# A change to a kernel

A Trainium2 kernel in raw Bass. Each change is traced through the code before it is run; then its result is given, and at the end why.

## The inputs

From the reference program:

~~~python
kernel_name = 'mk_xattn_ffn_d1_seqx_r4_7cec41'
~~~

The reference program's inputs, by name, type and shape:

~~~text
x: float32 [32, 256, 256]
ctx_1024: float32 [32, 77, 256]
mask_BxS2_bk0: bool [32, 77]
L0_xattn_ln_x_g: float32 [256]
L0_xattn_ln_x_b: float32 [256]
L0_xattn_ln_l_g: float32 [256]
L0_xattn_ln_l_b: float32 [256]
L0_xattn_q_gamma: float32 [64]
L0_xattn_k_gamma: float32 [64]
L0_xattn_W_q: float32 [256, 256]
L0_xattn_W_kv: float32 [256, 512]
L0_xattn_W_out: float32 [256, 256]
L0_xattn_b_out: float32 [256]
L0_ffn_gate_weight: float32 [8, 256]
L0_ffn_gate_bias: float32 [8]
L0_ffn_up_weights: float32 [8, 128, 256]
L0_ffn_down_weights: float32 [8, 256, 128]
L0_ffn_shared_up_weight: float32 [512, 256]
L0_ffn_shared_down_weight: float32 [256, 512]
~~~

## The kernel

This version passes the check below. Parts that the changes do not touch are left out, as marked.

~~~python
from contextlib import ExitStack
import concourse.bass as bass
from concourse import mybir
F32 = mybir.dt.float32
F32R = mybir.dt.float32r
U8 = mybir.dt.uint8
ALU = mybir.AluOpType
ACT = mybir.ActivationFunctionType
AX_X = mybir.AxisListType.X
LN_EPS = 1e-5
RMS_EPS = 1e-8
MASKED = 3.0e38
ROUTED_SCALE = 2.5
DMA = 16
def build(nc, x, ctx_in, mask, g_x, b_x, g_l, b_l, q_gamma, k_gamma, w_q, w_kv, w_out, b_out,
          gate_t, gate_bias, up_t, down_t, out):
    B, S, D = x.shape
    C = ctx_in.shape[1]
    P = 128
    DH = q_gamma.shape[0]
    H = D // DH
    T = S // P
    FT = D // P
    KEYS = S + C
    CH = 3
    KC = KEYS // CH
    KPAD = KEYS + KEYS % 2
    E = gate_t.shape[1]
# ... lines 29 to 36 left out
    with ExitStack() as stack:
        def sb(name, shape, dt=F32):
            return stack.enter_context(nc.sbuf_tensor(name, shape, dt))
        def sem(name):
            return stack.enter_context(nc.semaphore(name))
        ident = sb("ident", [P, P])
        head_sel = sb("head_sel", [P, 2])
        lower = sb("lower", [P, E, E])
# ... lines 45 to 50 left out
        bout_row = sb("bout_row", [P, D])
        gbias = sb("gbias", [P, E])
        w_stage = sb("w_stage", [P, FT, 4 * D])
        up_stage = sb("up_stage", [P, FT, F * P])
        down_stage = sb("down_stage", [P, F, D])
        gate_stage = sb("gate_stage", [P, FT, E])
# ... lines 57 to 63 stand in the diff
        mask_row = sb("mask_row", [P, KEYS])
        x_res = sb("x_res", [P, T, D])
        stats1 = sb("stats1", [P, T + 1, 6])
        mv1 = sb("mv1", [P, T + 1, 2])
        var1 = sb("var1", [P, T + 1])
        rstd1 = sb("rstd1", [P, T + 1])
        x_hat = sb("x_hat", [P, T, D])
        c_hat = sb("c_hat", [C, D])
        ln_t = sb("ln_t", [P, FT, KEYS])
        ln_hi, ln_lo = sb("ln_hi", [P, FT, KEYS], F32R), sb("ln_lo", [P, FT, KEYS], F32R)
# ... lines 74 to 80 left out
        k_scale = sb("k_scale", [KC, CH * H])
        k_rms = sb("k_rms", [KC, CH, D])
# ... lines 83 to 91 left out
        probs_t = sb("probs_t", [KC, PT_RING, CH * P])
        attn = sb("attn", [P, U, DH])
        at_hi, at_lo = sb("at_hi", [P, FT, S], F32R), sb("at_lo", [P, FT, S], F32R)
        x1 = sb("x1", [P, T, D])
        stats2 = sb("stats2", [P, T, 6])
        mv2 = sb("mv2", [P, T, 2])
        var2 = sb("var2", [P, T])
# ... lines 99 to 104 stand in the diff
        biased = sb("biased", [P, T, E])
        pair_hi = sb("pair_hi", [P, T * G, 2])
        pair_lo = sb("pair_lo", [P, T * G, 2])
        top1 = sb("top1", [P, T * G])
# ... lines 109 to 113 left out
        in_group = sb("in_group", [P, T, E])
        above = sb("above", [P, T, E, E])
        tied = sb("tied", [P, T, E, E])
        tied_low = sb("tied_low", [P, T, E, E])
# ... lines 118 to 131 left out
        attn_ps = stack.enter_context(nc.psum_tensor("attn_ps", [P, 4, 512], F32))
        up_ps = stack.enter_context(nc.psum_tensor("up_ps", [P, 2, 512], F32))
        down_ps = stack.enter_context(nc.psum_tensor("down_ps", [P, 2, 512], F32))
        weights_in, up_in, down_in = sem("weights_in"), sem("up_in"), sem("down_in")
        vectors_in = sem("vectors_in")
        x_loaded, c_loaded, mask_loaded = sem("x_loaded"), sem("c_loaded"), sem("mask_loaded")
        stored = sem("stored")
        consts, zeroed = sem("consts"), sem("zeroed")
        w_hi_done, w_lo_done = sem("w_hi_done"), sem("w_lo_done")
        gamma_done, head_sel_done = sem("gamma_done"), sem("head_sel_done")
        lnt_ps, q_ps, kv_ps, qn_ps, kt_ps = sem("lnt_ps"), sem("q_ps"), sem("kv_ps"), sem("qn_ps"), sem("kt_ps")
        score_ps, pt_ps, pv_ps = sem("score_ps"), sem("pt_ps"), sem("pv_ps")
        at_ps, out_ps, x2t_ps, logit_ps = sem("at_ps"), sem("out_ps"), sem("x2t_ps"), sem("logit_ps")
        up_done, down_done = sem("up_done"), sem("down_done")
        ln_full_done = sem("ln_full_done")
        q_hi_done, q_sq_done = sem("q_hi_done"), sem("q_sq_done")
        k_sq_done, v_done, k_hi_done = sem("k_sq_done"), sem("v_done"), sem("k_hi_done")
        prob_done, pt_done = sem("prob_done"), sem("pt_done")
        at_hi_done, x2_hi_done, exp_neg_done = sem("at_hi_done"), sem("x2_hi_done"), sem("exp_neg_done")
        relu_done, relu2_done = sem("relu_done"), sem("relu2_done")
        ln1_step, var1_done, x_hat_done, mask_done = sem("ln1_step"), sem("var1_done"), sem("x_hat_done"), sem("mask_done")
        ln_hi_done, q_lo_done, q_norm_done = sem("ln_hi_done"), sem("q_lo_done"), sem("q_norm_done")
        k_sum_done, k_norm_done, k_rms_done, k_lo_done = sem("k_sum_done"), sem("k_norm_done"), sem("k_rms_done"), sem("k_lo_done")
# ... lines 155 to 164 stand in the diff
        block = stack.enter_context(nc.Block())
        def steps(eng, step):
            step(0, False, True)
            step(1, True, True)
# ... lines 169 to 172 left out
        def _(sp):
# ... lines 174 to 181 left out
            def store(b):
                sp.wait_ge(acc_done, b * ACC + ACC)
                sp.dma_start(out[b].rearrange("(t p) d -> p t d", p=P), acc[:]).then_inc(stored, DMA)
            load(0, True)
            sp.dma_start(w_stage[:, :, 0:D], w_q.rearrange("(k p) n -> p k n", p=P)).then_inc(weights_in, DMA)
            sp.dma_start(w_stage[:, :, D:3 * D], w_kv.rearrange("(k p) n -> p k n", p=P)).then_inc(weights_in, DMA)
            sp.dma_start(w_stage[:, :, 3 * D:4 * D], w_out.rearrange("(k p) n -> p k n", p=P)).then_inc(weights_in, DMA)
            sp.dma_start(gate_stage[:], gate_t.rearrange("(k p) n -> p k n", p=P)).then_inc(weights_in, DMA)
# ... lines 190 to 201 left out
        def _(pe):
            def split_product(out_ap, stationary, moving, first, last):
                (s_hi, s_lo), (m_hi, m_lo) = stationary, moving
                nc.tensor.matmul(out_ap, s_hi, m_hi, start=first, stop=False)
                nc.tensor.matmul(out_ap, s_hi, m_lo, start=False, stop=False)
                return nc.tensor.matmul(out_ap, s_lo, m_hi, start=False, stop=last)
            def transpose_ln(b, experts):
# ... lines 209 to 212 left out
                for ft in range(FT):
                    if experts:
                        pe.wait_ge(relu_done, (b - 2) * PAIRS + PAIRS - 1 + ft)
                    for t in range(T):
                        nc.tensor.transpose(up_ps[:, ft, t * P:(t + 1) * P], x_hat[:, t, ft * P:(ft + 1) * P], ident[:])
                    nc.tensor.transpose(up_ps[:, ft, S:KEYS], c_hat[:, ft * P:(ft + 1) * P],
                                        ident[0:C, 0:C]).then_inc(lnt_ps, 1)
            def project_q(b):
                for ft in range(FT):
                    for k in range(FT):
                        cols = slice(ft * P, (ft + 1) * P)
                        last = split_product(up_ps[:, 0, ft * S:(ft + 1) * S],
                                             (w_hi[:, k, cols], w_lo[:, k, cols]),
                                             (ln_hi[:, k, 0:S], ln_lo[:, k, 0:S]), k == 0, k == FT - 1)
# ... lines 227 to 234 stand in the diff
                for k in range(FT):
                    last = split_product(attn_ps[0:KC, c, :], (ln_hi[:, k, rows], ln_lo[:, k, rows]),
                                         (w_hi[:, k, D:3 * D], w_lo[:, k, D:3 * D]), k == 0, k == FT - 1)
                last.then_inc(kv_ps, 1)
            def sum_q_squares(b, first):
                pe.wait_ge(q_sq_done, b + 1)
                if first:
                    pe.wait_ge(head_sel_done, 1)
                for t in range(T):
                    for ft in range(FT):
                        last = nc.tensor.matmul(up_ps[:, 1, t * H + 2 * ft:t * H + 2 * ft + 2],
# ... lines 246 to 258 stand in the diff
                    pe.wait_ge(k_hi_done, b * FT + u + 1)
                    pe.wait_ge(k_lo_done, b * FT + u + 1)
                elif u >= 3:
                    pe.wait_ge(masked_done, b * U + u - 2)
                ft, rows = h // 2, slice((h % 2) * DH, (h % 2 + 1) * DH)
                cols = slice(t * P, (t + 1) * P)
                split_product(attn_ps[:, u % 3, 0:KPAD], (q_hi[rows, ft, cols], q_lo[rows, ft, cols]),
                              (k_hi[rows, ft, :], k_lo[rows, ft, :]), True, True).then_inc(score_ps, 1)
            def transpose_probs(b, u):
# ... lines 268 to 272 left out
                for c in range(CH):
                    last = nc.tensor.transpose(attn_ps[0:KC, (u + 2) % 3, c * P:(c + 1) * P],
                                               probs[:, u, c * KC:(c + 1) * KC], ident[:])
                last.then_inc(pt_ps, 1)
            def probs_times_v(b, u, first):
# ... lines 278 to 284 stand in the diff
                    last = nc.tensor.matmul(attn_ps[:, 3, u * DH:(u + 1) * DH],
                                            probs_t[:, u % PT_RING, c * P:(c + 1) * P],
                                            v_sb[:, c, h * DH:(h + 1) * DH], start=(c == 0), stop=(c == CH - 1))
                last.then_inc(pv_ps, 1)
# ... lines 289 to 295 stand in the diff
                    for ft in range(FT):
                        last = nc.tensor.transpose(up_ps[:, 1, ft * S + t * P:ft * S + (t + 1) * P],
                                                   attn[:, t * H + 2 * ft:t * H + 2 * ft + 2, :], ident[:])
                last.then_inc(at_ps, 1)
            def project_out(b):
                pe.wait_ge(at_hi_done, b + 1)
                pe.wait_ge(at_lo_done, b + 1)
                for t in range(T):
                    for k in range(FT):
                        cols = slice(t * P, (t + 1) * P)
                        last = split_product(attn_ps[:, 3, t * D:(t + 1) * D], (at_hi[:, k, cols], at_lo[:, k, cols]),
                                             (w_hi[:, k, 3 * D:4 * D], w_lo[:, k, 3 * D:4 * D]), k == 0, k == FT - 1)
                last.then_inc(out_ps, 1)
            def transpose_x2(b):
                pe.wait_ge(x2_hat_done, b + 1)
                for t in range(T):
                    for ft in range(FT):
                        last = nc.tensor.transpose(attn_ps[:, 3, ft * S + t * P:ft * S + (t + 1) * P],
                                                   x2_hat[:, t, ft * P:(ft + 1) * P], ident[:])
                last.then_inc(x2t_ps, 1)
            def router(b):
                pe.wait_ge(x2_hi_done, b + 1)
# ... lines 318 to 326 stand in the diff
                    pe.wait_ge(w_lo_done, 3)
                if p == 0:
                    pe.wait_ge(x2_hi_done, b + 1)
                    pe.wait_ge(x2_lo_done, b + 1)
                    if following:
                        pe.wait_ge(q_lo_done, b + 2)
                if p == 1 and following:
# ... lines 334 to 336 left out
                for j in range(2):
                    for k in range(FT):
                        cols = slice((2 * p + j) * P, (2 * p + j + 1) * P)
                        last = split_product(up_ps[:, p % 2, j * S:(j + 1) * S], (up_hi[:, k, cols], up_lo[:, k, cols]),
                                             (x2_hi[:, k, :], x2_lo[:, k, :]), k == 0, k == FT - 1)
                last.then_inc(up_done, 1)
            def hidden(f, t):
                cols = slice((f % 2) * S + t * P, (f % 2) * S + (t + 1) * P)
                slot = (f // 2) % HID_RING
                return hid_hi[:, slot, cols], hid_lo[:, slot, cols]
            def down_shared(b, t, first):
                if t == 0:
                    pe.wait_ge(hid_hi_done, b * PAIRS + SP_PAIRS)
                    pe.wait_ge(hid_lo_done, b * PAIRS + SP_PAIRS)
                    if not first:
                        pe.wait_ge(acc_done, b * ACC)
                for f in range(FS):
                    last = split_product(down_ps[:, 0, t * D:(t + 1) * D], hidden(f, t),
                                         (down_hi[:, f, :], down_lo[:, f, :]), f == 0, f == FS - 1)
                if t == T - 1:
                    last.then_inc(down_done, 1)
            def down_expert(b, e, first):
                f = FS + e
                pe.wait_ge(hid_hi_done, b * PAIRS + f // 2 + 1)
                pe.wait_ge(hid_lo_done, b * PAIRS + f // 2 + 1)
                if e > 0:
                    pe.wait_ge(acc_done, b * ACC + 2 * e - 1)
                elif not first:
                    pe.wait_ge(acc_done, b * ACC - 2)
                for t in range(T):
                    last = split_product(down_ps[:, (e + 1) % 2, t * D:(t + 1) * D], hidden(f, t),
                                         (down_hi[:, f, :], down_lo[:, f, :]), True, True)
                last.then_inc(down_done, 1)
            def step(b, experts, following):
                first = isinstance(b, int) and b == 0
                f, f_first = (b - 1, isinstance(b, int) and b == 1)
                def ffn(what, n):
                    if experts:
                        if what == "up":
                            up(f, n, f_first)
                        elif what == "shared":
                            down_shared(f, n, f_first)
                        else:
                            down_expert(f, n, f_first)
# ... lines 381 to 389 stand in the diff
                scores(b, 2)
                scores(b, 3)
                ffn("shared", 0)
                scores(b, 4)
                scores(b, 5)
                ffn("shared", 1)
# ... lines 396 to 398 left out
                ffn("up", 3)
                transpose_probs(b, 1)
                probs_times_v(b, 0, first)
                ffn("down", 0)
# ... lines 403 to 407 left out
                ffn("down", 1)
                transpose_probs(b, 4)
                probs_times_v(b, 3, first)
                ffn("down", 2)
                transpose_probs(b, 5)
                ffn("up", 5)
                probs_times_v(b, 4, first)
                ffn("down", 3)
                if following:
                    transpose_ln(b + 1, experts)
                probs_times_v(b, 5, first)
# ... lines 419 to 425 stand in the diff
                    project_kv(b + 1, 1)
# ... lines 427 to 432 stand in the diff
                    project_q(b + 1)
                ffn("down", 6)
                ffn("down", 7)
                transpose_x2(b)
# ... lines 437 to 444 left out
            up(B - 1, 0, False, False)
# ... lines 446 to 450 left out
            up(B - 1, 3, False)
            down_expert(B - 1, 0, False)
            down_expert(B - 1, 1, False)
            up(B - 1, 4, False)
            down_expert(B - 1, 2, False)
            down_expert(B - 1, 3, False)
            up(B - 1, 5, False)
            for e in range(4, E):
                down_expert(B - 1, e, False)
        @block.scalar
        def _(act):
            def split_hi(n, dst, src):
# ... lines 463 to 476 stand in the diff
                    act.wait_ge(score_ps, b * U)
                    act.wait_ge(qn_ps, b)
                qv = up_ps[:, 0, :].rearrange("p (f s) -> p f s", f=FT)
                nc.scalar.activation(q_hi[:], qv, ACT.Copy).then_inc(q_hi_done, 1)
                nc.scalar.activation(q_sq[:], qv, ACT.Square).then_inc(q_sq_done, 1)
            def k_squares(b, part, first):
                act.wait_ge(kv_ps, b * CH + 2 + part)
                if not first:
                    act.wait_ge(k_sum_done, b * 2)
                nc.scalar.activation(k_sq[:, PARTS[part], :], attn_ps[0:KC, PARTS[part], 0:D],
                                     ACT.Square).then_inc(k_sq_done, 1)
            def v_out(b, first):
                if not first:
                    act.wait_ge(pv_ps, b * U)
                nc.scalar.activation(v_sb[:], attn_ps[0:KC, 0:CH, D:2 * D], ACT.Copy).then_inc(v_done, 1)
            def k_high(b, first):
                for ft in range(FT):
                    act.wait_ge(kt_ps, b * FT + ft + 1)
                    if not first:
                        act.wait_ge(score_ps, b * U)
                    nc.scalar.activation(k_hi[:, ft, 0:KEYS], attn_ps[:, ft, 0:KEYS], ACT.Copy,
                                         scale=gam_qk[:]).then_inc(k_hi_done, 1)
            def softmax(b, u, first):
                act.wait_ge(neg_max_done, b * T + u // H + 1)
                if not first:
                    act.wait_ge(pt_ps, b * U - U + u + 1)
                    act.wait_ge(row_inv_done, b)
                nc.scalar.activation(probs[:, u, :], masked[:, u, :], ACT.Exp, bias=neg_max[:, u:u + 1],
                                     scale=q_scale[:, u:u + 1], accum_out=row_sum[:, u:u + 1]).then_inc(prob_done, 1)
            def pt_out(b, u, first):
                act.wait_ge(pt_ps, b * U + u + 1)
                if not first or u >= PT_RING:
                    act.wait_ge(pv_ps, b * U + u + 1 - PT_RING)
                nc.scalar.activation(probs_t[:, u % PT_RING, :], attn_ps[0:KC, (u + 2) % 3, 0:CH * P],
                                     ACT.Copy).then_inc(pt_done, 1)
            def attn_high(b, first):
# ... lines 513 to 515 left out
                nc.scalar.activation(at_hi[:], up_ps[:, 1, :].rearrange("p (f s) -> p f s", f=FT),
                                     ACT.Copy).then_inc(at_hi_done, 1)
            def x2_high(b, first):
                act.wait_ge(x2t_ps, b + 1)
                if not first:
                    act.wait_ge(up_done, b * PAIRS)
# ... lines 522 to 532 stand in the diff
                act.wait_ge(relu_done, b * PAIRS + p + 1)
                if not first or p >= 2:
                    act.wait_ge(hid_hi_done, b * PAIRS + p - 1)
                    act.wait_ge(hid_lo_done, b * PAIRS + p - 1)
                nc.scalar.activation(relu2[:, p % 2, :], relu_sb[:, p % 2, :], ACT.Square).then_inc(relu2_done, 1)
            def step(b, experts, following):
                first = isinstance(b, int) and b == 0
                f, f_first = b - 1, isinstance(b, int) and b == 1
                ffn = (lambda p: hidden(f, p, f_first)) if experts else (lambda p: None)
                if first:
                    act.wait_ge(up_in, DMA)
# ... lines 544 to 566 stand in the diff
                ffn(5)
                if following:
                    ln_full(b + 1, False)
                pt_out(b, 6, first)
                pt_out(b, 7, first)
                attn_high(b, first)
                if following:
                    k_squares(b + 1, 0, False)
                    k_squares(b + 1, 1, False)
                    v_out(b + 1, False)
# ... lines 577 to 583 stand in the diff
            k_squares(0, 0, True)
            k_squares(0, 1, True)
            v_out(0, True)
            q_out(0, True)
            steps(act, step)
            hidden(B - 1, 0, False)
            router_exp(B - 1, False)
# ... lines 591 to 593 left out
        def _(dve):
            def carry():
                nc.vector.memset(carrier[:], 0.0)
            def layer_norm1(b, first):
# ... lines 598 to 607 left out
                nc.vector.tensor_scalar(mask_row[:, S:KEYS], mask_in[:], -1.0, MASKED, ALU.add, ALU.mult).then_inc(mask_done, 1)
                if first:
                    dve.wait_ge(zeroed, 1)
                for t in range(T + 1):
                    rows = P if t < T else C
                    nc.vector.bn_aggr(mv1[0:rows, t, :], stats1[0:rows, t, :]).then_inc(ln1_step, 1)
# ... lines 614 to 616 left out
                nc.vector.tensor_scalar(var1[:, 0:T], mv1[:, 0:T, 1], 1.0 + LN_EPS, LN_EPS * LN_EPS, ALU.mult, ALU.add)
                nc.vector.tensor_scalar(var1[0:C, T:T + 1], mv1[0:C, T, 1:2], LN_EPS, None, ALU.add).then_inc(var1_done, 1)
            def normalize1(b, first):
                dve.wait_ge(rstd1_done, b + 1)
                if not first:
                    dve.wait_ge(lnt_ps, b * FT)
                for t in range(T):
                    nc.vector.tensor_scalar(x_hat[:, t, :], x_in[:, t, :], mv1[:, t, 0:1], rstd1[:, t:t + 1],
                                            ALU.subtract, ALU.mult)
# ... lines 626 to 635 stand in the diff
                nc.vector.tensor_tensor(q_lo[:], up_ps[:, 0, :].rearrange("p (f s) -> p f s", f=FT), q_hi[:],
                                        ALU.subtract).then_inc(q_lo_done, 1)
            def q_norms(b, first):
                dve.wait_ge(qn_ps, b + 1)
                if not first:
                    dve.wait_ge(q_scale_done, b)
                nc.vector.tensor_scalar(q_norm[:], up_ps[:, 1, 0:U], DH * RMS_EPS * RMS_EPS, None,
                                        ALU.max).then_inc(q_norm_done, 1)
            def k_norms(b, part, first):
                cs = PARTS[part]
                cols = slice(cs.start * H, cs.stop * H)
                dve.wait_ge(k_sq_done, b * 2 + part + 1)
                nc.vector.tensor_reduce(k_sum[:, cols], k_sq[:, cs, :].rearrange("p c (h d) -> p (c h) d", d=DH), AX_X,
                                        ALU.add).then_inc(k_sum_done, 1)
                dve.wait_ge(k_sum_done, b * 2 + part + 1)
                if not first:
# ... lines 652 to 668 stand in the diff
                                               k_hi[:, ft, 0:KEYS], ALU.mult, ALU.subtract).then_inc(k_lo_done, 1)
            def mask_scores(b, u, first):
                if u % 2 == 0:
                    dve.wait_ge(score_ps, b * U + u + 2)
# ... lines 673 to 677 left out
                nc.vector.tensor_tensor_reduce(masked[:, u, :], attn_ps[:, u % 3, 0:KEYS], mask_row[:], 1.0, -MASKED,
                                               ALU.add, ALU.max, row_max[:, u:u + 1]).then_inc(masked_done, 1)
            def negate_max(b, t):
                cols = slice(t * H, (t + 1) * H)
                dve.wait_ge(masked_done, b * U + (t + 1) * H)
                dve.wait_ge(q_scale_done, b + 1)
                nc.vector.scalar_tensor_tensor(neg_max[:, cols], row_max[:, cols], -1.0, q_scale[:, cols],
                                               ALU.mult, ALU.mult).then_inc(neg_max_done, 1)
# ... lines 686 to 688 left out
            def attn_out(b, first):
# ... lines 690 to 693 left out
                nc.vector.tensor_tensor(attn[:], attn_ps[:, 3, :].rearrange("p (u d) -> p u d", d=DH),
                                        row_inv[:].unsqueeze(2).to_broadcast([P, U, DH]), ALU.mult).then_inc(attn_done, 1)
            def attn_low(b):
                dve.wait_ge(at_hi_done, b + 1)
                nc.vector.tensor_tensor(at_lo[:], up_ps[:, 1, :].rearrange("p (f s) -> p f s", f=FT), at_hi[:],
                                        ALU.subtract).then_inc(at_lo_done, 1)
            def layer_norm2(b, first):
# ... lines 701 to 703 left out
                nc.vector.tensor_tensor(x1[:], attn_ps[:, 3, :].rearrange("p (t d) -> p t d", d=D), x_res[:],
                                        ALU.add).then_inc(x1_done, 1)
# ... lines 706 to 715 left out
                nc.vector.tensor_scalar(var2[:], mv2[:, :, 1], LN_EPS, None, ALU.add).then_inc(var2_done, 1)
            def normalize2(b, first):
# ... lines 718 to 720 left out
                for t in range(T):
                    last = nc.vector.tensor_scalar(x2_hat[:, t, :], x1[:, t, :], mv2[:, t, 0:1], rstd2[:, t:t + 1],
                                                   ALU.subtract, ALU.mult)
                last.then_inc(x2_hat_done, 1)
            def x2_low(b):
                dve.wait_ge(x2_hi_done, b + 1)
                nc.vector.tensor_tensor(x2_lo[:], attn_ps[:, 3, :].rearrange("p (f s) -> p f s", f=FT), x2_hi[:],
                                        ALU.subtract).then_inc(x2_lo_done, 1)
            def route(b, *levels):
                for level in levels:
                    route_level(b, level)
            def route_level(b, level):
                upto = (0, 1, 2, 3, 5, 8, 9, 10, 12, 13, 15, 16, 17, 18, 19, 20, 21, 22, 23)
# ... lines 734 to 744 stand in the diff
                elif level == 3:
                    nc.vector.tensor_tensor(biased[:], score[:], gbias[:].unsqueeze(1).to_broadcast([P, T, E]),
                                            ALU.add).then_inc(router_step, 1)
                elif level == 4:
                    nc.vector.tensor_tensor(pair_hi[:], quad[:, :, :, 0], quad[:, :, :, 1], ALU.max).then_inc(router_step, 1)
                    nc.vector.tensor_tensor(pair_lo[:], quad[:, :, :, 0], quad[:, :, :, 1], ALU.min).then_inc(router_step, 1)
                elif level == 5:
                    nc.vector.tensor_tensor(top1[:], pair_hi[:, :, 0], pair_hi[:, :, 1], ALU.max).then_inc(router_step, 1)
                    nc.vector.tensor_tensor(mid_a[:], pair_hi[:, :, 0], pair_hi[:, :, 1], ALU.min).then_inc(router_step, 1)
                    nc.vector.tensor_tensor(mid_b[:], pair_lo[:, :, 0], pair_lo[:, :, 1], ALU.max).then_inc(router_step, 1)
                elif level == 6:
                    nc.vector.tensor_tensor(top2[:], mid_a[:], mid_b[:], ALU.max).then_inc(router_step, 1)
                elif level == 7:
                    nc.vector.tensor_tensor(group_sum[:].rearrange("p t g -> p (t g)"), top1[:], top2[:],
                                            ALU.add).then_inc(router_step, 1)
                elif level == 8:
                    nc.vector.tensor_tensor(group_sel[:, :, 0], group_sum[:, :, 0], group_sum[:, :, 1],
                                            ALU.is_ge).then_inc(router_step, 1)
                    nc.vector.tensor_tensor(group_sel[:, :, 1], group_sum[:, :, 0], group_sum[:, :, 1],
                                            ALU.is_lt).then_inc(router_step, 1)
                elif level == 9:
                    nc.vector.tensor_tensor(in_group[:].rearrange("p t (g q) -> p (t g) q", g=G),
                                            biased[:].rearrange("p t (g q) -> p (t g) q", g=G),
                                            group_sel[:].rearrange("p t g -> p (t g)").unsqueeze(2)
                                            .to_broadcast([P, T * G, E // G]), ALU.mult).then_inc(router_step, 1)
                elif level == 10:
                    nc.vector.tensor_tensor(above[:], other, own, ALU.is_gt).then_inc(router_step, 1)
                    nc.vector.tensor_tensor(tied[:], other, own, ALU.is_equal).then_inc(router_step, 1)
# ... lines 773 to 792 left out
            def hidden_high(b, p, first):
                dve.wait_ge(relu2_done, b * PAIRS + p + 1)
                used = {0: -4, 1: -2, 2: 0, 3: 1, 4: 1, 5: 3}[p]
                if p >= HID_RING or not first:
                    dve.wait_ge(down_done, b * (E + 1) + used)
                nc.vector.tensor_copy(hid_hi[:, p % HID_RING, :], relu2[:, p % 2, :]).then_inc(hid_hi_done, 1)
            def add_shared(b, first):
                dve.wait_ge(down_done, b * (E + 1) + 1)
                if not first:
                    dve.wait_ge(stored, b * DMA)
                nc.vector.tensor_tensor(acc[:], down_ps[:, 0, :].rearrange("p (t d) -> p t d", d=D), x1[:],
                                        ALU.add).then_inc(acc_done, 1)
            def add_expert(b, e):
                dve.wait_ge(down_done, b * (E + 1) + e + 2)
                if e == 0:
                    dve.wait_ge(router_step, b * ROUTER_STEPS + ROUTER_STEPS)
                for t in range(T):
                    dve.wait_ge(acc_done, b * ACC + (2 * e + t if e else 1))
                    nc.vector.scalar_tensor_tensor(acc[:, t, :], down_ps[:, (e + 1) % 2, t * D:(t + 1) * D],
                                                   route_w[:, t, e:e + 1], acc[:, t, :], ALU.mult,
                                                   ALU.add).then_inc(acc_done, 1)
            def split_lo(dst, src, hi):
                nc.vector.tensor_tensor(dst, src, hi, ALU.subtract).then_inc(w_lo_done, 1)
            def step(b, experts, following):
                first = isinstance(b, int) and b == 0
                f, f_first = b - 1, isinstance(b, int) and b == 1
                def high(p):
                    if experts:
                        hidden_high(f, p, f_first)
                def add(e):
                    if experts:
                        add_expert(f, e)
# ... lines 825 to 835 stand in the diff
                    dve.wait_ge(w_hi_done, 3)
# ... lines 837 to 845 stand in the diff
                negate_max(b, 0)
                routing(8)
                high(2)
                routing(9, 10)
                mask_scores(b, 4, first)
                mask_scores(b, 5, first)
                routing(11, 12)
                if experts:
                    add_shared(f, f_first)
                routing(13)
# ... lines 856 to 862 left out
                routing(17)
                high(3)
                routing(18)
                add(0)
                if following:
                    normalize1(b + 1, False)
                add(1)
                high(4)
                add(2)
                high(5)
                add(3)
                if following:
# ... lines 875 to 895 stand in the diff
                    last = nc.vector.memset(head_sel[h * DH:(h + 1) * DH, block_head:block_head + 1], float(h == block_head))
            last.then_inc(head_sel_done, 1)
            layer_norm1(0, True)
            dve.wait_ge(vectors_in, 10 * DMA)
# ... lines 900 to 918 stand in the diff
            add_shared(f, False)
            hidden_high(f, 3, False)
            add_expert(f, 0)
            add_expert(f, 1)
# ... lines 923 to 926 left out
            for e in range(4, E):
                add_expert(f, e)
        @block.gpsimd
        def _(pool):
            def inverse_root(dst, src, done):
                nc.gpsimd.tensor_tensor(dst, src, minus_half[0:src.shape[0], 0:src.shape[1]], ALU.pow).then_inc(done, 1)
            def rstd_first(b, first):
                pool.wait_ge(var1_done, b + 1)
                if not first:
# ... lines 936 to 943 stand in the diff
                    pool.wait_ge(x1_done, b)
                nc.gpsimd.tensor_tensor(x_res[:], x_in[:], bout_row[:].unsqueeze(1).to_broadcast([P, T, D]),
                                        ALU.add).then_inc(x_res_done, 1)
# ... lines 947 to 951 left out
            def k_scales(b, part, first):
                cols = slice(PARTS[part].start * H, PARTS[part].stop * H)
                pool.wait_ge(k_norm_done, b * 2 + part + 1)
                if not first:
                    pool.wait_ge(k_rms_done, b * CH)
# ... lines 957 to 962 left out
            def hidden_low(b, p):
                pool.wait_ge(hid_hi_done, b * PAIRS + p + 1)
                nc.gpsimd.tensor_tensor(hid_lo[:, p % HID_RING, :], relu2[:, p % 2, :], hid_hi[:, p % HID_RING, :],
                                        ALU.subtract).then_inc(hid_lo_done, 1)
# ... lines 967 to 987 left out
            for h in range(2):
                rows = slice(h * DH, (h + 1) * DH)
# ... lines 990 to 1016 left out
def kernel(x, ctx_1024, mask_BxS2_bk0, L0_xattn_ln_x_g, L0_xattn_ln_x_b, L0_xattn_ln_l_g, L0_xattn_ln_l_b,
# ... lines 1018 to 1024 left out
    up, down = np.asarray(L0_ffn_up_weights), np.asarray(L0_ffn_down_weights)
    experts, inner, dim = up.shape
# ... lines 1027 to 1043 left out
~~~

## The check

Each version is built for the chip and then run in the instruction-level simulator with its race detector on. The run must end, and the outputs must be finite and agree with the reference within bounds. A version can fail by a data race, a semaphore race, a deadlock, NaN or inf, wrong values, a read of memory that it has not written, or a refusal by the build. The simulator fills memory that was never written with NaN and refuses most reads of bytes that still belong to an earlier tile.

## Change 1, to the kernel above

~~~diff
--- before.py
+++ after.py
@@ -57,7 +57,7 @@
         w_hi, w_lo = sb("w_hi", [P, FT, 4 * D], F32R), sb("w_lo", [P, FT, 4 * D], F32R)
         up_hi, up_lo = sb("up_hi", [P, FT, F * P], F32R), sb("up_lo", [P, FT, F * P], F32R)
         down_hi, down_lo = sb("down_hi", [P, F, D], F32R), sb("down_lo", [P, F, D], F32R)
-        gate_hi, gate_lo = sb("gate_hi", [P, FT, E], F32R), sb("gate_lo", [P, FT, E], F32R)
+        gate_parts = sb("gate_parts", [P, FT, 2 * E], F32R)
         x_in = sb("x_in", [P, T, D])
         c_in = sb("c_in", [C, D])
         mask_in = sb("mask_in", [P, C], U8)
@@ -99,6 +99,7 @@
         rstd2 = sb("rstd2", [P, T])
         x2_hat = sb("x2_hat", [P, T, D])
         x2_hi, x2_lo = sb("x2_hi", [P, FT, S], F32R), sb("x2_lo", [P, FT, S], F32R)
+        logits = sb("logits", [P, T, E])
         exp_neg = sb("exp_neg", [P, T, E])
         sig_den = sb("sig_den", [P, T, E])
         score = sb("score", [P, T, E])
@@ -155,10 +156,12 @@
         masked_done, neg_max_done = sem("masked_done"), sem("neg_max_done")
         row_inv_done, attn_done, at_lo_done, x1_done = sem("row_inv_done"), sem("attn_done"), sem("at_lo_done"), sem("x1_done")
         ln2_step, var2_done, x2_hat_done, x2_lo_done = sem("ln2_step"), sem("var2_done"), sem("x2_hat_done"), sem("x2_lo_done")
-        router_step, hid_hi_done, acc_done = sem("router_step"), sem("hid_hi_done"), sem("acc_done")
+        logits_done, router_step = sem("logits_done"), sem("router_step")
+        hid_hi_done, acc_done = sem("hid_hi_done"), sem("acc_done")
         rstd1_done, ln_lo_done, x_res_done = sem("rstd1_done"), sem("ln_lo_done"), sem("x_res_done")
         q_scale_done, k_scale_done, rstd2_done, hid_lo_done = sem("q_scale_done"), sem("k_scale_done"), sem("rstd2_done"), sem("hid_lo_done")
         PARTS = (slice(1, 3), slice(0, 1))
+        K_ORDER = (1, 0, 2)
         LN1_STEPS = 2 * (T + 1)
         LN2_STEPS = 2 * T
         ROUTER_STEPS = 23
@@ -227,8 +230,8 @@
                 last.then_inc(q_ps, 1)
             def project_kv(b, c):
                 if c == 1:
-                    pe.wait_ge(ln_hi_done, b + 1)
-                    pe.wait_ge(ln_lo_done, b + 1)
+                    pe.wait_ge(ln_hi_done, (b + 1) * FT)
+                    pe.wait_ge(ln_lo_done, (b + 1) * FT)
                 if not (isinstance(b, int) and b == 0):
                     pe.wait_ge(pt_done, b * U - {1: 2, 2: 1, 0: 0}[c])
                 rows = slice(c * KC, (c + 1) * KC)
@@ -246,13 +249,14 @@
                                                 q_sq[:, ft, t * P:(t + 1) * P], head_sel[:], start=True, stop=True)
                 last.then_inc(qn_ps, 1)
             def transpose_k(b):
-                pe.wait_ge(k_rms_done, b * CH + CH)
                 pe.wait_ge(v_done, b + 1)
-                for ft in range(FT):
-                    for c in range(CH):
+                for i, c in enumerate(K_ORDER):
+                    pe.wait_ge(k_rms_done, b * CH + max(i + 1, 2))
+                    for ft in range(FT):
                         last = nc.tensor.transpose(attn_ps[:, ft, c * KC:(c + 1) * KC],
                                                    k_rms[:, c, ft * P:(ft + 1) * P], ident[0:KC, 0:KC])
-                    last.then_inc(kt_ps, 1)
+                        if i == CH - 1:
+                            last.then_inc(kt_ps, 1)
             def scores(b, u):
                 t, h = divmod(u, H)
                 if u < 2:
@@ -278,7 +282,7 @@
                 if u == 0:
                     if not first:
                         pe.wait_ge(x2_lo_done, b)
-                        pe.wait_ge(exp_neg_done, b)
+                        pe.wait_ge(logits_done, b)
                 pe.wait_ge(pt_done, b * U + u + 1)
                 h = u % H
                 for c in range(CH):
@@ -289,7 +293,7 @@
             def transpose_attn(b, following):
                 pe.wait_ge(attn_done, b + 1)
                 if following:
-                    pe.wait_ge(ln_full_done, b + 2)
+                    pe.wait_ge(ln_full_done, (b + 2) * FT)
                 else:
                     pe.wait_ge(relu_done, b * PAIRS)
                 for t in range(T):
@@ -318,9 +322,11 @@
                 pe.wait_ge(x2_lo_done, b + 1)
                 for t in range(T):
                     for k in range(FT):
-                        cols = slice(t * P, (t + 1) * P)
-                        last = split_product(attn_ps[:, 3, t * E:(t + 1) * E], (x2_hi[:, k, cols], x2_lo[:, k, cols]),
-                                             (gate_hi[:, k, :], gate_lo[:, k, :]), k == 0, k == FT - 1)
+                        rows = slice(t * P, (t + 1) * P)
+                        nc.tensor.matmul(attn_ps[:, 3, 2 * t * E:2 * (t + 1) * E], x2_hi[:, k, rows],
+                                         gate_parts[:, k, :], start=k == 0, stop=False)
+                        last = nc.tensor.matmul(attn_ps[:, 3, 2 * t * E:(2 * t + 1) * E], x2_lo[:, k, rows],
+                                                gate_parts[:, k, 0:E], start=False, stop=k == FT - 1)
                 last.then_inc(logit_ps, 1)
             def up(b, p, first, following=True):
                 if first and p == 0:
@@ -381,9 +387,9 @@
                 transpose_k(b)
                 sum_q_squares(b, first)
                 ffn("up", 0)
+                ffn("up", 1)
                 if experts:
                     router(f)
-                ffn("up", 1)
                 scores(b, 0)
                 scores(b, 1)
                 ffn("up", 2)
@@ -419,7 +425,6 @@
                 transpose_probs(b, 6)
                 ffn("down", 4)
                 transpose_probs(b, 7)
-                ffn("down", 5)
                 probs_times_v(b, 6, first)
                 probs_times_v(b, 7, first)
                 if following:
@@ -427,6 +432,7 @@
                 transpose_attn(b, following)
                 if following:
                     project_kv(b + 1, 2)
+                ffn("down", 5)
                 project_out(b)
                 if following:
                     project_kv(b + 1, 0)
@@ -463,14 +469,14 @@
                 nc.scalar.activation(dst, src, ACT.Copy).then_inc(w_hi_done, 1)
             def ln_full(b, first):
                 if not first:
-                    act.wait_ge(ln_hi_done, b)
-                    act.wait_ge(ln_lo_done, b)
+                    act.wait_ge(ln_hi_done, b * FT)
+                    act.wait_ge(ln_lo_done, b * FT)
                 for ft in range(FT):
                     act.wait_ge(lnt_ps, b * FT + ft + 1)
                     for k, cols in enumerate((slice(0, S), slice(S, KEYS))):
                         last = nc.scalar.activation(ln_t[:, ft, cols], up_ps[:, ft, cols], ACT.Identity,
                                                     bias=ln_b[:, k, ft:ft + 1], scale=ln_g[:, k, ft:ft + 1])
-                last.then_inc(ln_full_done, 1)
+                    last.then_inc(ln_full_done, 1)
             def q_out(b, first):
                 act.wait_ge(q_ps, b + 1)
                 if not first:
@@ -522,11 +528,10 @@
                 nc.scalar.activation(x2_hi[:], attn_ps[:, 3, :].rearrange("p (f s) -> p f s", f=FT),
                                      ACT.Copy).then_inc(x2_hi_done, 1)
             def router_exp(b, first):
-                act.wait_ge(logit_ps, b + 1)
+                act.wait_ge(logits_done, b + 1)
                 if not first:
                     act.wait_ge(router_step, (b - 1) * ROUTER_STEPS + 1)
-                nc.scalar.activation(exp_neg[:], attn_ps[:, 3, 0:T * E].rearrange("p (t e) -> p t e", t=T),
-                                     ACT.Exp, scale=-1.0).then_inc(exp_neg_done, 1)
+                nc.scalar.activation(exp_neg[:], logits[:], ACT.Exp, scale=-1.0).then_inc(exp_neg_done, 1)
             def hidden(b, p, first):
                 act.wait_ge(up_done, b * PAIRS + p + 1)
                 nc.scalar.activation(relu_sb[:, p % 2, :], up_ps[:, p % 2, :], ACT.Relu).then_inc(relu_done, 1)
@@ -544,23 +549,24 @@
                     split_hi(1, up_hi[:], up_stage[:])
                 k_high(b, first)
                 ffn(0)
-                if experts:
-                    router_exp(f, f_first)
                 if first:
                     act.wait_ge(down_in, DMA)
                     split_hi(2, down_hi[:], down_stage[:])
                 ffn(1)
+                if experts:
+                    router_exp(f, f_first)
                 ffn(2)
-                for u in range(5):
+                for u in range(4):
                     softmax(b, u, first)
                 pt_out(b, 0, first)
                 ffn(3)
+                pt_out(b, 1, first)
+                softmax(b, 4, first)
+                pt_out(b, 2, first)
                 softmax(b, 5, first)
-                pt_out(b, 1, first)
+                ffn(4)
                 softmax(b, 6, first)
-                pt_out(b, 2, first)
                 softmax(b, 7, first)
-                ffn(4)
                 pt_out(b, 3, first)
                 pt_out(b, 4, first)
                 pt_out(b, 5, first)
@@ -577,7 +583,7 @@
                     q_out(b + 1, False)
                 x2_high(b, first)
             act.wait_ge(weights_in, 4 * DMA)
-            nc.scalar.activation(gate_hi[:], gate_stage[:], ACT.Copy)
+            nc.scalar.activation(gate_parts[:, :, 0:E], gate_stage[:], ACT.Copy)
             split_hi(0, w_hi[:], w_stage[:])
             act.wait_ge(vectors_in, 10 * DMA)
             ln_full(0, True)
@@ -626,10 +632,11 @@
                 nc.vector.tensor_scalar(c_hat[:], c_in[:], mv1[0:C, T, 0:1], rstd1[0:C, T:T + 1],
                                         ALU.subtract, ALU.mult).then_inc(x_hat_done, 1)
             def ln_high(b, first):
-                dve.wait_ge(ln_full_done, b + 1)
-                if not first:
-                    dve.wait_ge(kv_ps, b * CH)
-                nc.vector.tensor_copy(ln_hi[:], ln_t[:]).then_inc(ln_hi_done, 1)
+                if not first:
+                    dve.wait_ge(q_ps, b)
+                for ft in range(FT):
+                    dve.wait_ge(ln_full_done, b * FT + ft + 1)
+                    nc.vector.tensor_copy(ln_hi[:, ft, :], ln_t[:, ft, :]).then_inc(ln_hi_done, 1)
             def q_low(b):
                 dve.wait_ge(q_hi_done, b + 1)
                 dve.wait_ge(q_sq_done, b + 1)
@@ -652,17 +659,16 @@
                     dve.wait_ge(k_scale_done, b * 2)
                 nc.vector.tensor_scalar(k_norm[:, cols], k_sum[:, cols], 1.0 / DH, RMS_EPS * RMS_EPS, ALU.mult,
                                         ALU.max).then_inc(k_norm_done, 1)
-            def k_normalize(b, part, first):
-                dve.wait_ge(k_scale_done, b * 2 + part + 1)
+            def k_normalize(b, c, first):
+                dve.wait_ge(k_scale_done, b * 2 + (2 if c == 0 else 1))
                 dve.wait_ge(v_done, b + 1)
                 if not first:
                     dve.wait_ge(kt_ps, b * FT)
-                for c in range(PARTS[part].start, PARTS[part].stop):
-                    nc.vector.tensor_tensor(
-                        k_rms[:, c, :].rearrange("p (h d) -> p h d", d=DH),
-                        attn_ps[0:KC, c, 0:D].rearrange("p (h d) -> p h d", d=DH),
-                        k_scale[:, c * H:(c + 1) * H].unsqueeze(2).to_broadcast([KC, H, DH]),
-                        ALU.mult).then_inc(k_rms_done, 1)
+                nc.vector.tensor_tensor(
+                    k_rms[:, c, :].rearrange("p (h d) -> p h d", d=DH),
+                    attn_ps[0:KC, c, 0:D].rearrange("p (h d) -> p h d", d=DH),
+                    k_scale[:, c * H:(c + 1) * H].unsqueeze(2).to_broadcast([KC, H, DH]),
+                    ALU.mult).then_inc(k_rms_done, 1)
             def k_low(b, ft):
                 dve.wait_ge(k_hi_done, b * FT + ft + 1)
                 nc.vector.scalar_tensor_tensor(k_lo[:, ft, 0:KEYS], attn_ps[:, ft, 0:KEYS], gam_qk[:],
@@ -734,11 +740,16 @@
                 quad = biased[:].rearrange("p t (g a c) -> p (t g) a c", a=2, c=2)
                 other = in_group[:].unsqueeze(2).to_broadcast([P, T, E, E])
                 own = in_group[:].unsqueeze(3).to_broadcast([P, T, E, E])
-                if level == 1:
+                if level == 0:
+                    dve.wait_ge(logit_ps, b + 1)
+                elif level == 1:
                     dve.wait_ge(exp_neg_done, b + 1)
                 else:
                     dve.wait_ge(router_step, b * ROUTER_STEPS + upto[level - 1])
-                if level == 1:
+                if level == 0:
+                    nc.vector.tensor_reduce(logits[:], attn_ps[:, 3, 0:T * 2 * E].rearrange("p (t a e) -> p t e a", t=T, a=2),
+                                            AX_X, ALU.add).then_inc(logits_done, 1)
+                elif level == 1:
                     nc.vector.tensor_scalar(sig_den[:], exp_neg[:], 1.0, None, ALU.add).then_inc(router_step, 1)
                 elif level == 2:
                     nc.vector.reciprocal(score[:], sig_den[:]).then_inc(router_step, 1)
@@ -825,11 +836,11 @@
                 def routing(*levels):
                     if experts:
                         route(f, *levels)
-                q_norms(b, first)
                 k_low(b, 0)
                 k_low(b, 1)
                 high(0)
-                routing(1, 2, 3)
+                high(1)
+                routing(0, 1, 2, 3)
                 if first:
                     dve.wait_ge(w_hi_done, 2)
                     split_lo(up_lo[:], up_stage[:], up_hi[:])
@@ -837,9 +848,7 @@
                     split_lo(down_lo[:], down_stage[:], down_hi[:])
                 mask_scores(b, 0, first)
                 mask_scores(b, 1, first)
-                routing(4)
-                high(1)
-                routing(5, 6)
+                routing(4, 5, 6)
                 mask_scores(b, 2, first)
                 mask_scores(b, 3, first)
                 routing(7)
@@ -875,21 +884,23 @@
                     ln_high(b + 1, False)
                 invert_sums(b)
                 add(4)
-                add(5)
                 attn_out(b, first)
                 attn_low(b)
                 if following:
                     k_norms(b + 1, 0, False)
+                add(5)
                 layer_norm2(b, first)
                 if following:
                     k_norms(b + 1, 1, False)
                 normalize2(b, first)
                 if following:
-                    k_normalize(b + 1, 0, False)
-                    k_normalize(b + 1, 1, False)
+                    for c in K_ORDER:
+                        k_normalize(b + 1, c, False)
                     q_low(b + 1)
                 x2_low(b)
                 add(6)
+                if following:
+                    q_norms(b + 1, False)
                 add(7)
             for h in range(2):
                 for block_head in range(2):
@@ -900,19 +911,20 @@
             nc.vector.tensor_tensor(gam_qk[:], gam_q[:], gam_k[:], ALU.mult).then_inc(gamma_done, 1)
             normalize1(0, True)
             dve.wait_ge(w_hi_done, 1)
-            nc.vector.tensor_tensor(gate_lo[:], gate_stage[:], gate_hi[:], ALU.subtract)
+            nc.vector.tensor_tensor(gate_parts[:, :, E:2 * E], gate_stage[:], gate_parts[:, :, 0:E], ALU.subtract)
             split_lo(w_lo[:], w_stage[:], w_hi[:])
             ln_high(0, True)
             k_norms(0, 0, True)
             k_norms(0, 1, True)
-            k_normalize(0, 0, True)
-            k_normalize(0, 1, True)
+            for c in K_ORDER:
+                k_normalize(0, c, True)
             q_low(0)
+            q_norms(0, True)
             dve.wait_ge(gamma_done, 1)
             steps(dve, step)
             f = B - 1
             hidden_high(f, 0, False)
-            route(f, *range(1, 10))
+            route(f, *range(10))
             hidden_high(f, 1, False)
             route(f, *range(10, 19))
             hidden_high(f, 2, False)
@@ -936,8 +948,10 @@
                     pool.wait_ge(x_hat_done, b)
                 inverse_root(rstd1[:], var1[:], rstd1_done)
             def ln_low(b):
-                pool.wait_ge(ln_hi_done, b + 1)
-                nc.gpsimd.tensor_tensor(ln_lo[:], ln_t[:], ln_hi[:], ALU.subtract).then_inc(ln_lo_done, 1)
+                for ft in range(FT):
+                    pool.wait_ge(ln_hi_done, b * FT + ft + 1)
+                    nc.gpsimd.tensor_tensor(ln_lo[:, ft, :], ln_t[:, ft, :], ln_hi[:, ft, :],
+                                            ALU.subtract).then_inc(ln_lo_done, 1)
             def residual(b, first):
                 pool.wait_ge(x_loaded, b * DMA + DMA)
                 if not first:
~~~

### Trace

1. Hunks, in order.
- gate_hi and gate_lo become gate_parts [P, FT, 2E].
- A new SBUF buffer logits [P, T, E] and a new semaphore logits_done. K_ORDER is (1, 0, 2).
- project_kv, transpose_attn, ln_full, ln_high and ln_low count per ft.
- transpose_k loops c outside ft, touching attn_ps banks 0 and 1.
- probs_times_v waits on logits_done.
- router writes 2E columns per t in bank 3 and moves behind up 1. down 5 moves behind project_kv(b+1, 2).
- ACT: router_exp reads logits and moves behind hidden 1; softmax, pt_out and hidden 4 are reordered.
- DVE: route level 0; k_normalize per chunk; high(1) earlier; add(5) later; q_norms at the end of the previous step.
- ln_high's reuse wait changes from kv_ps to q_ps.

2. Shapes. The view of `up_ps[:, 0, :]` as (f s) and project_kv's 2D columns in a 512-column bank give D = 256, FT = 2. Reading E = 8 and ACC = 17 off the code's index arithmetic, router columns are t=0: 0..15 and t=1: 16..31, all within 512.

3. Router arithmetic. At t=0, k=0, `start=k == 0` clears the bank's bits and writes 0..15 with x2_hi times (gate_hi | gate_lo). The second matmul adds x2_lo*gate_hi onto 0..7. At k=1 both add. t=1 starts again: does that spoil t=0? The Trainium skill's PSUM page says first_mm clears bits, not data, and t=0 gets no later add, so its sums stay. Level 0 views (t a e) as t e a and sums over a: the same three products as before. Columns 8..15 never see stop=True; the PSUM page says last_mm has no observable effect, and the last matmul in the bank does carry stop. Only one tensor input comes from PSUM, and the fp32 output goes to SBUF.

4. gate_parts writers. ACT writes 0:E, then split_hi(0) increments w_hi_done. DVE waits `dve.wait_ge(w_hi_done, 1)`, reads 0:E and writes E:2E, disjoint. split_lo(w_lo) follows on DVE and signals w_lo_done, well ahead of the first router. Both halves are written before any read.

5. Bank 3 after the router. Level 0 of f waits logit_ps f+1, reads, and increments logits_done to f+1 = b. probs_times_v(b, 0) waits `logits_done, b` before writing bank 3. exp now reads SBUF, so it needs no bank wait. Can logits be overwritten while exp still reads it? Level 1 of f-1 waited exp_neg_done before level 0 of f issued, so no. Level indices: level 2 uses upto[1] = 1, unchanged, and level 0 takes its own branch.

6. Cycle through router_exp? DVE: k_low 0, 1, high(0), high(1), level 0, then level 1 waits for exp. high(1) needs relu2_done f*6+2, from ACT hidden 1, which now precedes router_exp. It also needs down_done f*9-2, from the previous step. PE: up 0, up 1, router, scores 0 and 1; none needs DVE past level 0. No cycle. The tail keeps hidden_high 0, level 0, exp after hidden 0; some PE tail lines are left out.

7. ln counts. Batch b adds 2 to each semaphore. Batch 0: ln_full_done 1, 2; ln_high waits 1, 2; ln_low waits ln_hi_done 1, 2; project_kv waits 2. ln_full(1) waits ln_hi_done 2 and ln_lo_done 2. transpose_attn(0) waits (0+2)*2 = 4, both batches. ln_high(1) waits q_ps 1: is kv of batch 0 also finished? k_norms(0, 1) already waited on k_sq_done, which followed kv_ps 3, and PE matmuls complete in order. ln_lo inherits the ordering through ln_hi_done. Reuse is covered.

8. transpose_k. k_normalize runs c = 1, 0, 2 and increments each time. Chunk 0 waits k_scale_done 2 (PARTS[1]); chunks 1 and 2 need only 1. PE waits for 2 before touching banks 0 and 1: chunks 1 and 0 have then left those banks. DVE may still read chunk 2 in bank 2, which PE does not write. c=2 needs count 3, matching position i=2. The kt_ps increments come at c=2 for ft=0, then ft=1, so ACT's k_high(0) reads bank 0 while PE writes bank 1. scores(b, 2) writes bank 2 after count 3. These are distinct banks or waited ones.

9. q_norms at the end of step b, waiting qn_ps b+2. PE reaches it through down 6 (acc 11, add 4), down 7 (acc 13, add 5 done), transpose_x2(b), transpose_k(b+1) and sum_q_squares(b+1). Does any need add(7)? down 7 waits `b * ACC + 2 * e - 1` = 13 and add(7) only comes later; nothing there needs it. q_sq_done comes from q_out(b+1), already required by q_low. For batch 0, PE step 0 opens with the same pair and head_sel_done is early. Would an earlier q_scale overwrite meet softmax readers? q_norms follows x2_low(b), which waited x2_hi_done, behind every softmax on ACT. Bank 1 next goes to up 1, whose wait lines 334 to 336 are left out; in step 0 it goes to transpose_ln(1), behind x_hat_done, and DVE reaches that after q_norms(0).

10. down 5 and add(5). PE: kv(b+1,1), transpose_attn, kv(b+1,2), down 5 (acc 9, add 3 done). DVE: add 4, attn_out, attn_low, k_norms(b+1,0), add 5. k_norms needs k_squares part 0 after kv_ps +2, ahead of down 5 on PE. project_out needs at_lo_done, before add 5. No loop. Bank 0 of down_ps: down 7 waits for 13, the end of add 5. The hid ring slot for p=1 waits down_done -2, the previous batch's e5, which still covers the moved down 5.

11. ACT reorder. pt_out(1) needs transpose 1, probability 1 and bank 0 freed by mask 6; softmax 4 needs mask 7. Neither needs softmax 4 first. hidden 4 now precedes softmax 6 and 7: up 4 must lie in lines 403 to 407, before down 1 and transpose 4, so its predecessors need at most probabilities 0..3. Its relu2 waits ask for hid counts of 3, from high(2). pt_out(3) still follows softmax 7. The order remains drainable.

12. high(1) early: relu2 slot 1 is read by DVE and Pool, and ACT hidden 3 still waits hid_hi_done and hid_lo_done f*6+2. x2_hi reuse by x2_high waits up_done for all pairs, of which pairs 2 to 5 lie behind the moved router on PE.

13. Weighing. No fault follows from the printed lines. The riskiest access is level 0's DVE read of bank 3 ahead of probs_times_v, closed by `pe.wait_ge(logits_done, b)`. Remaining doubt lies in the left-out waits, the unmatched stop on half the columns, and a possible slot cycle in the reordered queues. The forecast is a pass.

Verdict before the run: it passes the check (chance of passing: 85 in 100).

### Result

The version passed the check.

## Why change 1 passed

A near version deadlocked:

~~~text
DeadlockException: Deadlock detected!
simulate(): machine quiescent with 5 timeline(s) still parked — deadlock:
  Core 0: PE waits for DVE, DVE waits for PE.
  The program has branches, so an instruction said to be still to come may never run.
  Core 0: PE is stuck at I-652 (EventSemaphore, just before kernel.py:301): attn_done (Sem155) is 1 and must be >= 2. DVE I-2618 (TensorTensor, kernel.py:700) would add 1, but comes 4 instructions after I-2611, where DVE is stuck; 2 more instructions would add to it.
[cut]
~~~

From that version to this one:

~~~diff
--- before.py
+++ after.py
@@ -885,9 +885,9 @@
                 invert_sums(b)
                 add(4)
-                add(5)
                 attn_out(b, first)
                 attn_low(b)
                 if following:
                     k_norms(b + 1, 0, False)
+                add(5)
                 layer_norm2(b, first)
                 if following:
~~~

The place where this change could most easily break is the move of `ffn("down", 5)` on PE. It now stands behind `transpose_attn(b, following)`, which begins with `pe.wait_ge(attn_done, b + 1)`. On DVE, `add_expert` begins with `dve.wait_ge(down_done, b * (E + 1) + e + 2)`, so `add(5)` cannot start before that expert product is done. The change therefore also moves `add(5)` behind `attn_out`, `attn_low` and `k_norms(b + 1, 0, False)`.

The near version kept `add(5)` ahead of `attn_out`. Step 1 is the first step with experts, and there the message shows PE parked at attn_done, which is 1 and must be 2. The add is a DVE TensorTensor 4 instructions after the one where DVE is stuck. That stuck instruction is likely the down_done wait in `add(5)`; the message does not name it. PE would post down_done only after the transposes, so each engine waits for the other.

In the passing order, `attn_out` raises attn_done first, PE goes on through `transpose_attn` and `project_kv(b + 1, 2)` to expert 5, and `add(5)` can finish. `layer_norm2` still follows, and `project_out` comes after expert 5 on PE. The rule is in the code: a wait must not stand before the signal that its own producer needs. The message confirms it.

On a chip. No chip run of this version is shown, and a pass in the simulator leaves that open.

The trace in hindsight. The forecast was right. Step 10 decided it: it laid the two queues side by side, placed `attn_out` before `add 5` and `transpose_attn` before `down 5`, and concluded "No loop". It did not spell out that the old place of `add(5)` would close one, which is what the near version's run shows. Recounted: with E = 8, expert 5 waits for acc 9, which `add(3)` completes, and expert 7 waits for 13, which `add(5)` completes.

Step 9 rested on left-out lines for the waits before bank 1 is rewritten, in `up` and in `transpose_ln`; step 11 inferred where pair 4 stands on PE. The pass settles for the simulator the doubts about those waits, the stop flags and a slot cycle.

To carry over. When a product moves behind a wait on one engine's queue, check that its consumer on the other engine also stands behind the instruction which satisfies that wait.
